# A change to a kernel

A Trainium2 kernel in raw Bass. Each change is traced through the code before it is run; then its result is given, and at the end why.

## The inputs

From the reference program:

~~~python
kernel_name = 'mk_gps_d1_gnn_r32_6e814c'
~~~

The reference program's inputs, by name, type and shape:

~~~text
x: float32 [3125, 256]
src: int32 [50000]
dst: int32 [50000]
L0_gnn_W: float32 [8, 256, 256]
L0_gnn_att_src: float32 [8, 256]
L0_gnn_att_dst: float32 [8, 256]
L0_gnn_bias_gat: float32 [8, 256]
L0_gnn_gate_weights: float32 [8]
L0_gnn_ln_gamma: float32 [256]
L0_gnn_ln_beta: float32 [256]
L0_gnn_Wo: float32 [256, 256]
L0_gnn_bo: float32 [256]
L0_mix_w_norm1: float32 [256]
L0_mix_w_qkv: float32 [256, 768]
L0_mix_w_out: float32 [256, 256]
L0_mix_b_out: float32 [256]
L0_mix_w_norm2: float32 [256]
L0_ffn_gate_w: float32 [256, 16]
L0_ffn_gate_b: float32 [16]
L0_ffn_w1: float32 [16, 256, 512]
L0_ffn_b1: float32 [16, 512]
L0_ffn_w2: float32 [16, 512, 256]
L0_ffn_b2: float32 [16, 256]
L0_ffn_gamma: float32 [256]
L0_ffn_beta: float32 [256]
~~~

## The kernel

This version passes the check below. Parts that the changes do not touch are left out, as marked.

~~~python
from contextlib import ExitStack
import concourse.bass as bass
from concourse import mybir
P = 128
N, D, H = 3125, 256, 8
KD = D // P
NT = -(-N // P)
NP = NT * P
LAST = N - (NT - 1) * P
NE = 50000
CHUNKS = -(-NE // P)
DW = P // H
WINDOWS = -(-N // DW)
STEPS = CHUNKS + WINDOWS - 1
G = 8
GROUPS = -(-STEPS // G)
SJ = -(-(GROUPS * G) // P)
SP_ = SJ * P
# ... lines 19 to 22 left out
QH = 8
HD = D // QH
# ... lines 25 to 30 stand in the diff
ALU = mybir.AluOpType
ACT = mybir.ActivationFunctionType
AX = mybir.AxisListType
ds = bass.ds
class Count:
    def __init__(self, sem, n=1):
        self.sem, self.n = sem, n
    def at(self, t, k=None):
        return t * self.n + (self.n if k is None else k)
def wait(eng, count, t, k=None):
    v = count.at(t, k)
    if not isinstance(v, int) or v > 0:
        eng.wait_ge(count.sem, v)
def pipeline(eng, n, stages, U=2, extra=2, between=None):
    L = max(lag for lag, _ in stages)
# ... lines 46 to 48 left out
        for lag, stage in stages:
# ... lines 50 to 60 left out
        for lag, stage in stages:
# ... lines 62 to 64 left out
def tile(T, t, lo, hi):
    return T[:, t, lo:hi] if isinstance(t, int) else T[:, ds(t, 1), lo:hi].rearrange("p t f -> p (t f)")
def col(T, t, n=1):
    return T[:, t * n:t * n + n] if isinstance(t, int) else T[:, ds(t * n, n)]
def row(T, t):
    return T[t * P:(t + 1) * P, :] if isinstance(t, int) else T[ds(t * P, P), :]
def at_row(ap):
    return bass.IndirectOffsetOnAxis(ap=ap, axis=0)
class Line:
    def __init__(self, sem):
        self.sem, self.n = sem, 0
    def on(self, eng):
        self.eng = eng
        return self
    def do(self, ins):
        ins.then_inc(self.sem, 1)
        self.n += 1
        self.eng.wait_ge(self.sem, self.n)
class Loads:
    def __init__(self, sem):
        self.sem, self.n = sem, 0
    def expect(self, n):
        self.n += n
    def wait(self, eng, but=0):
        eng.wait_ge(self.sem, 16 * (self.n - but))
def build(nc, a, out, dbg):
    with ExitStack() as top:
        def dram(name, shape, dt=F32):
            return nc.dram_tensor(name, shape, dt, kind="ExternalOutput" if dbg else "Internal").ap()
        def sb(name, shape, dt=F32, ctx=top):
            return ctx.enter_context(nc.sbuf_tensor(name, shape, dt))
        def ps(ctx, name, shape=(P, 512)):
            return ctx.enter_context(nc.psum_tensor(name, list(shape), F32))
        def sem(name):
            return top.enter_context(nc.semaphore(name))
# ... lines 100 to 108 stand in the diff
        o += 16 + SJ
# ... lines 110 to 119 stand in the diff
        node_ctx = ExitStack()
        xna = sb("xna", [P, NT, RW], ctx=node_ctx)
# ... lines 122 to 128 left out
        v_chain = Line(sem("v_chain"))
        consts = Loads(sem("consts_loaded"))
        moves = Loads(sem("sp_moved"))
        s_gate = sem("s_gate")
# ... lines 133 to 186 left out
                    sp.dma_start(cst[:, :], a["cst"][:, :]).then_inc(consts.sem, 16)
# ... lines 188 to 202 left out
                def _(pool):
                    pool.memset(xna[:, :, AS + H:RW], 0.0)
                    pool.memset(xna[:, :, ONE:ONE + 1], 1.0).then_inc(ones_in, 1)
                    pool.wait_ge(rows_ready, 1)
                    for j in range(SJ):
                        pool.indirect_dma_start(gsd[:, j, :, :].rearrange("p i n -> p (i n)"), None, a["src_dst"][:, :], at_row(rowc[:, 0, j:j + 1])).then_inc(s_gsd, 16)
                    pool.wait_ge(s_W, 32)
                    pool.wait_ge(s_att, 32)
                    for i in range(2):
                        pool.tensor_tensor(tmpW[:, 1 + i, :, :], W[:, 1, :, :], A[:, i, :, :], ALU.mult).then_inc(v_prod, 1)
# ... lines 213 to 405 left out
        with ExitStack() as ctx:
# ... lines 407 to 426 left out
            mdT = sb("mdT", [P, SJ, DW, 2, H], ctx=ctx)
            pA = ps(ctx, "pA", (P, 1024))
# ... lines 429 to 436 stand in the diff
            v_cw, cw_ps = sem("v_cw"), sem("cw_ps")
            consts.expect(5)
            s_rows = [sem(f"s_rows{c}") for c in range(U)]
            s_agg = [sem(f"s_agg{c}") for c in range(V2)]
            idx_in, masks, eqT_ps, eqT_sb = Count(sem("idx_in")), Count(sem("masks"), 3), Count(sem("eqT_ps")), Count(sem("eqT_sb"))
            adE_ps, scored, zT_ps, maxed = Count(sem("adE_ps")), Count(sem("scored"), 3), Count(sem("zT_ps")), Count(sem("maxed"), 5)
            exped, pT_ps, pw_in, prod, acced = Count(sem("exped"), 2), Count(sem("pT_ps")), Count(sem("pw_in")), Count(sem("prod"), G), Count(sem("acced"), G + 1)
            md_ps, md_sb = Count(sem("md_ps")), Count(sem("md_sb"))
            def md_bank(i):
                return (pA, pP)[i][:, 0:SJ * P]
            def half(g, c, r):
                return r * (U // V2) + c // V2
# ... lines 449 to 455 stand in the diff
                        wait(pool, prod, g - U)
                        wait(pool, idx_in, g)
                        pool.sem_inc(s_gate, 1)
                        for s in range(G):
                            pool.indirect_dma_start(rows[:, c, s, :], None, node_rows[:, :], at_row(idx[:, c, s:s + 1])).then_inc(s_rows[c], 16)
                    pipeline(pool, GROUPS, [(0, gather)], U, U)
                @block.vector
                def _(dve):
# ... lines 464 to 466 left out
                    def small_weights():
                        line = v_chain.on(dve)
                        consts.wait(dve)
                        for k in range(KD):
                            ins = dve.tensor_scalar(betaR[:, k, :], ones, gam[:, 1, k:k + 1], None, ALU.mult)
# ... lines 472 to 572 left out
                def _(pe):
# ... lines 574 to 599 left out
                    def product(lo, hi):
                        def stage(g, c, r):
                            if lo == 0:
                                wait(pe, pw_in, g)
                            for s in range(lo, hi):
                                if s >= 3:
                                    wait(pe, acced, g, s - 2)
                                elif not isinstance(g, int) or g > 0:
                                    wait(pe, acced, g - 1, G - 2 + s)
                                pe.matmul(pO[(c * G + s) % 3][:, 0:D + 1], pw[:, c % V2, s, :], rows[:, c, s, 0:D + 1], start=True, stop=True).then_inc(prod.sem, 1)
# ... lines 610 to 617 left out
                def _(sp):
                    sp.wait_ge(s_gad, 16 * SJ)
                    sp.dma_start(ad_step.rearrange("(j p) n -> p j n", p=P), gad[:, :, :]).then_inc(moves.sem, 16)
                    moves.wait(sp, 1)
                    sp.dma_start(adsd[:, :, :], ad_step.rearrange("(g s) (d h) -> (s d) g h", s=G, h=H)).then_inc(moves.sem, 16)
                    def store(g, c, r):
                        wait(sp, acced, g)
                        o8 = agg_rows[g * G:(g + 1) * G, :, :] if isinstance(g, int) else agg_rows[ds(g * G, G), :, :]
                        sp.dma_start(o8.rearrange("s p f -> p s f"), acc[:, c % V2, :, 0:D]).then_inc(s_agg[c % V2], 16)
                    sp.dma_start(WoT[:, :, :], a["WoT"].rearrange("(k p) n -> p k n", p=P)).then_inc(consts.sem, 16)
                    sp.dma_start(gam[:, 0, :], a["ln_gamma"][:, :]).then_inc(consts.sem, 16)
# ... lines 629 to 639 stand in the diff
                    moves.expect(1)
                    sp.dma_start(md_rows.rearrange("(j p d) m -> p j (d m)", p=P, d=DW), mdT[:, :, :, :, :].rearrange("p j d i h -> p j (d i h)")).then_inc(moves.sem, 16)
                    moves.wait(sp)
# ... lines 643 to 645 left out
        with ExitStack() as ctx:
            U = 4
# ... lines 648 to 652 left out
            on = sb("on", [P, 2, D], ctx=ctx)
# ... lines 654 to 665 left out
            pH = [ps(ctx, f"pH{c}") for c in range(2)]
# ... lines 667 to 672 left out
            with nc.Block() as block:
                @block.sync
                def _(sp):
# ... lines 676 to 748 left out
                def _(dve):
# ... lines 750 to 757 left out
                    def divide(t, c, r):
                        wait(dve, on_sb, t, 2)
                        for g in range(KD):
                            ins = dve.tensor_tensor(on[:, c % 2, g * P:(g + 1) * P].rearrange("p (b m) -> p b m", m=HD), z_of(c)[:, g, 0:P].rearrange("p (b m) -> p b m", m=HD),
                                                    rz[:, c % 2, QH + g * 4:QH + g * 4 + 4].unsqueeze(2).to_broadcast([P, 4, HD]), ALU.mult)
                        ins.then_inc(on_sb.sem, 1)
                    def residual(t, c, r):
# ... lines 765 to 795 left out
                    pipeline(dve, NT, [(0, z_sum), (4, rms_inverse), (0, z_inverse), (4, normed_sum), (0, divide), (4, with_x), (2, residual)], U, U, loops)
        with ExitStack() as ctx:
            lr = sb("lr", [P, 2], U32, ctx)
            AG = sb("AG", [P, 2, H, D], ctx=ctx)
            own = sb("own", [P, 2, H, D], ctx=ctx)
            aT = sb("aT", [P, 2, H * KD, P], ctx=ctx)
            betb = sb("betb", [P, D], ctx=ctx)
            gtw = sb("gtw", [P, KD, E], ctx=ctx)
# ... lines 804 to 809 stand in the diff
            yt = sb("yt", [P, 2, D], ctx=ctx)
            yT = sb("yT", [P, 2, KD, P], ctx=ctx)
            pA = [ps(ctx, f"pa{i}") for i in range(4)]
            pW, pG, pX, pY = ps(ctx, "pW_"), ps(ctx, "pG_"), ps(ctx, "pX_"), ps(ctx, "pY_")
            consts.expect(3)
            s_AG, s_xo = [sem(f"s_AG{c}") for c in range(2)], [sem(f"s_xo{c}") for c in range(2)]
# ... lines 816 to 821 stand in the diff
            r_sum, r_mom, r_std, r_inv, r_out = r_norm = norm_counts("res")
            y_sum, y_mom, y_std, y_inv, y_out = y_norm = norm_counts("y")
            with nc.Block() as block:
                @block.sync
                def _(sp):
                    sp.dma_start(betb[:, :], a["ffn_beta"].partition_broadcast(P)).then_inc(consts.sem, 16)
                    sp.dma_start(gtw[:, :, :], a["ffn_gate_w"].rearrange("(k p) n -> p k n", p=P)).then_inc(consts.sem, 16)
                    sp.dma_start(gtb[:, :], a["ffn_gate_b"].partition_broadcast(P)).then_inc(consts.sem, 16)
                    def store(t, c, r):
                        wait(sp, xo_in, t)
                        sp.dma_start(row(x2_rows, t), xo[:, c, :]).then_inc(s_xo[c], 16)
# ... lines 833 to 836 left out
                def _(pool):
                    def gather(t, c, r):
# ... lines 839 to 842 left out
                        pool.sem_inc(s_gate, 1)
                        pool.indirect_dma_start(AG[:, c, :, :].rearrange("p h f -> p (h f)"), None,
                                                agg_rows.rearrange("s (d h) f -> (s d) (h f)", h=H), at_row(lr[:, c:c + 1])).then_inc(s_AG[c], 16)
                    def with_bias(t, c, r):
                        wait(pool, r_sum, t - 2)
                        pool.tensor_tensor(xg[:, c, :], tile(xna, t, 0, D), gwb[:, :], ALU.add).then_inc(xg_in.sem, 1)
                    def with_beta(t, c, r):
                        if isinstance(t, int) and t == 0:
                            consts.wait(pool)
                        wait(pool, y_sum, t)
# ... lines 853 to 859 stand in the diff
                        wait(act, agg_in, t - 2)
                        wait(act, aT_ps, t - 2)
                        act.sem_inc(s_gate, 1)
                        for h in range(H):
                            ins = act.activation(own[:, c, h, :], tile(xna, t, 0, D), ACT.Copy, scale=al[:, 1, t, h:h + 1] if isinstance(t, int) else al[:, 1, ds(t, 1), h:h + 1].rearrange("p t h -> p (t h)"))
                        ins.then_inc(own_in.sem, 1)
                    def copy_a(t, c, r):
                        for i in range(2):
                            wait(act, aT_ps, t, 2 * i + 1)
                            wait(act, w_ps, t - 2)
                            act.activation(aT[:, c, 8 * i:8 * i + 4, :], pA[2 * i][:, :].rearrange("p (k f) -> p k f", k=4), ACT.Copy).then_inc(aT_a.sem, 1)
                    def root(i, counts):
                        def stage(t, c, r):
                            wait(act, counts[1], t)
                            act.activation(st[:, c, i, 7:8], st[:, c, i, 7:8], ACT.Sqrt, bias=eps[:, 0:1]).then_inc(counts[2].sem, 1)
                        return stage
                    def copy_n(t, c, r):
                        wait(act, nT_ps, t)
                        wait(act, g_ps, t - 2)
                        act.activation(nT[:, c, :, :], pX[:, 0:D].rearrange("p (k f) -> p k f", k=KD), ACT.Copy).then_inc(nT_sb.sem, 1)
                    def copy_y(t, c, r):
                        wait(act, yT_ps, t)
                        wait(act, lg_ps, t - 2)
                        act.activation(yT[:, c, :, :], pY[:, 0:D].rearrange("p (k f) -> p k f", k=KD), ACT.Copy).then_inc(yT_sb.sem, 1)
                    def keep_y(t, c, r):
# ... lines 885 to 891 stand in the diff
                    def turn_a(t, c, r):
                        wait(pe, agg_in, t)
# ... lines 894 to 899 left out
                    def weigh(lo, hi):
                        def stage(t, c, r):
# ... lines 902 to 911 left out
                    def turn_n(t, c, r):
# ... lines 913 to 917 left out
                    def project(t, c, r):
# ... lines 919 to 922 left out
                        mm.then_inc(g_ps.sem, 1)
# ... lines 924 to 938 stand in the diff
                        def stage(t, c, r):
                            if lo == 0:
                                dve.wait_ge(s_AG[c], (r + 1) * 16)
                                wait(dve, own_in, t)
                            for h in range(lo, hi):
                                ins = dve.scalar_tensor_tensor(out=own[:, c, h, :], in0=AG[:, c, h, :], scalar=al[:, 0, t, h:h + 1] if isinstance(t, int) else al[:, 0, ds(t, 1), h:h + 1].rearrange("p t h -> p (t h)"),
                                                               in1=own[:, c, h, :], op0=ALU.mult, op1=ALU.add)
                            if hi == H:
                                ins.then_inc(agg_in.sem, 1)
                        return stage
                    def copy_a(t, c, r):
# ... lines 950 to 953 left out
                    def residual(t, c, r):
# ... lines 955 to 958 left out
                    def node_out(t, c, r):
# ... lines 960 to 962 left out
                    def stats(i, counts):
                        def stage(t, c, r):
                            wait(dve, counts[0], t)
                            dve.sem_inc(s_gate, 1)
                            dve.bn_stats(st[:, c, i, 0:6], source(i, t, c)).then_inc(counts[1].sem, 1)
                        return stage
                    def moments(i, counts):
                        def stage(t, c, r):
                            wait(dve, counts[1], t, 1)
                            dve.sem_inc(s_gate, 1)
                            dve.bn_aggr(st[:, c, i, 6:8], st[:, c, i, 0:6]).then_inc(counts[1].sem, 1)
                        return stage
                    def inverse(i, counts):
                        def stage(t, c, r):
                            wait(dve, counts[2], t)
                            dve.reciprocal(st[:, c, i, 7:8], st[:, c, i, 7:8]).then_inc(counts[3].sem, 1)
                        return stage
                    def normalise(i, counts):
                        def stage(t, c, r):
                            wait(dve, counts[3], t)
                            if i:
                                wait(dve, yT_ps, t - 2)
                                wait(dve, y_kept, t - 2)
                            dve.tensor_scalar(yt[:, c, :] if i else res[:, c, :], source(i, t, c), st[:, c, i, 6:7], st[:, c, i, 7:8],
                                              ALU.subtract, ALU.mult).then_inc(counts[4].sem, 1)
# ... lines 988 to 1001 stand in the diff
        b1 = sb("b1", [P, E, FK], ctx=experts_ctx)
# ... lines 1003 to 1095 stand in the diff
            pH = [ps(ctx, f"pHe{c}") for c in range(2)]
            pY = [ps(ctx, f"pYe{c}") for c in range(2)]
            s_xe = [sem(f"s_xe{c}") for c in range(S3)]
            s_ye = [sem(f"s_ye{c}") for c in range(2)]
            xeT_ps, xeT_sb, w1_in, he_ps = (Count(sem(n)) for n in ("xeT_ps", "xeT_sb", "w1_in", "he_ps"))
            he_sb, ye_ps, ye_sb = (Count(sem(n)) for n in ("he_sb", "ye_ps", "ye_sb"))
            def nth(c, r, slots):
                return r * (U // slots) + c // slots
            def expert(eng, j):
                return eng.value_load(expert_of[0:1, j:j + 1] if isinstance(j, int) else expert_of[0:1, ds(j, 1)], min_val=0, max_val=E - 1)
            def of_expert(T, e, k):
                return T[:, ds(e, 1), k, :].rearrange("p e n -> p (e n)")
            with nc.Block() as block:
                @block.sync
# ... lines 1110 to 1116 stand in the diff
                    pe.wait_ge(s_we, 16 * (2 * E + 2))
                    def turn(j, c, r):
                        pe.wait_ge(s_xe[c % S3], (nth(c, r, S3) + 1) * 16)
                        wait(pe, xeT_sb, j - 2)
                        for k in range(KD):
                            mm = pe.transpose(pX[c % 2][:, k * P:(k + 1) * P], xe[:, c % S3, k * P:(k + 1) * P], ident)
                        mm.then_inc(xeT_ps.sem, 1)
                    def hidden(j, c, r):
                        wait(pe, w1_in, j)
                        wait(pe, xeT_sb, j)
# ... lines 1127 to 1133 stand in the diff
                        wait(pe, he_sb, j)
                        wait(pe, ye_sb, j - 2)
                        pe.sem_inc(s_gate, 1)
                        for f in range(FK):
                            mm = pe.matmul(pY[c % 2][:, 0:D], hT[:, c % 2, f, :], of_expert(w2, e, f), start=(f == 0), stop=(f == FK - 1))
                        mm.then_inc(ye_ps.sem, 1)
                    pipeline(pe, TILES, [(1, hidden), (0, turn), (2, output)], U, S3)
                @block.scalar
                def _(act):
                    act.wait_ge(s_we, 16 * (2 * E + 2))
                    def relu(j, c, r):
# ... lines 1145 to 1148 left out
                        for f in range(FK):
                            ins = act.activation(hT[:, c % 2, f, :], pH[c % 2][:, f * P:(f + 1) * P], ACT.Relu,
                                                 bias=b1[:, ds(e, 1), f:f + 1].rearrange("p e f -> p (e f)"))
                        ins.then_inc(he_sb.sem, 1)
                    pipeline(act, TILES, [(0, relu)], U, S3)
                @block.vector
                def _(dve):
                    dve.wait_ge(s_we, 16 * (2 * E + 2))
                    def copy_x(j, c, r):
                        wait(dve, xeT_ps, j)
                        wait(dve, he_ps, j - 2)
# ... lines 1160 to 1168 stand in the diff
                        if not isinstance(j, int) or j >= 2:
                            dve.wait_ge(s_ye[c % 2], nth(c, r, 2) * 16)
                        dve.sem_inc(s_gate, 1)
                        dve.tensor_tensor(ye[:, c % 2, :], pY[c % 2][:, 0:D], b2[:, ds(e, 1), :].rearrange("p e n -> p (e n)"), ALU.add).then_inc(ye_sb.sem, 1)
                    pipeline(dve, TILES, [(0, copy_x), (0, take_w1), (2, add_b2)], U, S3)
                @block.gpsimd
                def _(pool):
                    def store(j, c, r):
                        wait(pool, ye_sb, j)
                        pool.sem_inc(s_gate, 1)
                        pool.dma_start(row(ys_rows, j), ye[:, c % 2, :]).then_inc(s_ye[c % 2], 16)
                    pipeline(pool, TILES, [(0, store)], U, S3)
                    for c in range(2):
                        pool.wait_ge(s_ye[c], 16 * (TILES // 2))
        experts_ctx.close()
        with ExitStack() as ctx:
            U = 4
# ... lines 1186 to 1195 left out
            o_in = Count(sem("o_fin"), 2)
            def nth(c, r):
                return r * (U // 2) + c // 2
            with nc.Block() as block:
                @block.gpsimd
                def _(pool):
                    for t in range(NT):
                        wait(pool, v_in, t - U)
                        for k in range(2):
                            pool.indirect_dma_start(g[:, t % U, k, :], None, ys_rows[:, :], at_row(slot[:, k, t:t + 1])).then_inc(s_g[t % U], 16)
                @block.scalar
                def _(act):
                    def std(t, c, r):
                        wait(act, v_mom, t)
                        act.activation(sf[:, c, 7:8], sf[:, c, 7:8], ACT.Sqrt, bias=eps[:, 0:1]).then_inc(v_sd.sem, 1)
                    pipeline(act, NT, [(0, std)], U, U)
                @block.vector
                def _(dve):
                    consts.wait(dve)
                    def add_expert(k):
                        def stage(t, c, r):
                            if k == 0:
                                dve.wait_ge(s_g[c], (r + 1) * 32)
                            else:
                                wait(dve, v_in, t, 1)
                            w = wts[:, k, t:t + 1] if isinstance(t, int) else wts[:, k, ds(t, 1)]
                            dve.scalar_tensor_tensor(out=v[:, c, :], in0=g[:, c, k, :], scalar=w, in1=v[:, c, :] if k else tile(y_all, t, 0, D), op0=ALU.mult, op1=ALU.add).then_inc(v_in.sem, 1)
                        return stage
                    def stats(t, c, r):
                        wait(dve, v_in, t)
                        dve.sem_inc(s_gate, 1)
                        dve.bn_stats(sf[:, c, 0:6], v[:, c, :]).then_inc(v_mom.sem, 1)
                    def moments(t, c, r):
                        wait(dve, v_mom, t, 1)
                        dve.sem_inc(s_gate, 1)
                        dve.bn_aggr(sf[:, c, 6:8], sf[:, c, 0:6]).then_inc(v_mom.sem, 1)
                    def inverse(t, c, r):
                        wait(dve, v_sd, t)
                        dve.reciprocal(sf[:, c, 7:8], sf[:, c, 7:8]).then_inc(v_inv.sem, 1)
# ... lines 1235 to 1246 left out
                def _(sp):
# ... lines 1248 to 1251 left out
                    def store(t, c, r):
                        wait(sp, o_in, t)
                        sp.dma_start(row(out, t), o[:, c % 2, :]).then_inc(s_out[c % 2], 16)
# ... lines 1255 to 1257 left out
def constants():
    import numpy as np
    p = np.arange(P)
    same_step = (p[:, None] // DW == np.arange(G)[None, :]).repeat(H, axis=1)
    same_window = p[:, None] % (P // DW) == p[None, :] // DW
# ... lines 1263 to 1269 stand in the diff
    g = {k: np.asarray(v) for k, v in inputs.items()}
    x = np.zeros((NP, D), g["x"].dtype)
    x[:N] = g["x"]
    src = np.zeros((CHUNKS * P,), g["src"].dtype)
    dst = np.full((CHUNKS * P,), DST_PAD, g["dst"].dtype)
    src[:NE], dst[:NE] = g["src"], g["dst"]
    a = {"x": x, "src_dst": np.concatenate([src.reshape(CHUNKS, P), dst.reshape(CHUNKS, P)], axis=1), "cst": constants(),
# ... lines 1277 to 1298 left out
~~~

## The check

Each version is built for the chip and then run in the instruction-level simulator with its race detector on. The run must end, and the outputs must be finite and agree with the reference within bounds. A version can fail by a data race, a semaphore race, a deadlock, NaN or inf, wrong values, a read of memory that it has not written, or a refusal by the build. The simulator fills memory that was never written with NaN and refuses most reads of bytes that still belong to an earlier tile.

## Change 1, to the kernel above

~~~diff
--- before.py
+++ after.py
@@ -25,6 +25,7 @@
 E, F, FK = 16, 512, 512 // P
 TILES = 2 * NP // P + E
 SLOTS = TILES * P
+REC = 2 * E + 4
 LN_EPS, RMS_EPS, ATT_EPS = 1e-5, 1e-6, 1e-6
 F32, BF16 = mybir.dt.float32, mybir.dt.bfloat16
 I32, U32 = mybir.dt.int32, mybir.dt.uint32
@@ -100,9 +101,9 @@
         node_rows = dram("node_rows", (NP, RW))
         ad_rows = dram("ad_rows", (NP, H))
         x2_rows = dram("x2_rows", (NP, D))
-        xs_rows, ys_rows = dram("xs_rows", (max(TILES, GROUPS) * P, D)), dram("ys_rows", (SLOTS, D))
+        xs_rows, ys_rows = dram("xs_rows", (E * NP + P, D)), dram("ys_rows", (SLOTS, D))
         agg_rows = dram("agg_rows", (GROUPS * G, P, D))
-        cst = sb("cst", [P, 4 * P + 16 + SJ + 2 * NT + 1 + G * H])
+        cst = sb("cst", [P, 4 * P + 16 + SJ + 2 * NT + 1 + G * H + 2 * E])
         ident, tri, ones, same_win = (cst[:, i * P:(i + 1) * P] for i in range(4))
         o = 4 * P
         iota16, step_no = cst[:, o:o + 16], cst[:, o + 16:o + 16 + SJ]
@@ -110,10 +111,13 @@
         tile_win, dst_no = cst[:, o:o + 2 * NT].rearrange("p (j t) -> p j t", t=NT), cst[:, o + 2 * NT:o + 2 * NT + 1]
         o += 2 * NT + 1
         same_step = cst[:, o:o + G * H].rearrange("p (s h) -> p s h", h=H)
+        o += G * H
+        from_end, part_row = cst[:, o:o + E], cst[:, o + E:o + 2 * E]
         eps = sb("eps", [P, 3])
         last_row = sb("last_row", [P, NT], U32)
         last_step = sb("last_step", [P, 2], U32)
-        lg = sb("lg", [P, NT, E])
+        picks = sb("picks", [P, NT, REC])
+        used = sb("used", [P, E])
         both_y = sb("qT_y", [P, NT * D])
         qT = both_y.rearrange("p (k n) -> p k n", k=KD)
         y_all = both_y.rearrange("p (t f) -> p t f", f=D)
@@ -429,8 +433,6 @@
             pP = ps(ctx, "pP", (P, 1024))
             pO = [ps(ctx, f"pO{i}") for i in range(3)]
             pM = ps(ctx, "pM")
-            zero = sb("zero", [P, D], ctx=ctx)
-            zero_in, s_zero = sem("zero_in"), sem("s_zero")
             bg = sb("bg", [P, H, D], ctx=ctx)
             gam = sb("gam", [P, 2, KD], ctx=ctx)
             betaR = sb("betaR", [P, KD, P], ctx=ctx)
@@ -449,7 +451,6 @@
             with nc.Block() as block:
                 @block.gpsimd
                 def _(pool):
-                    pool.memset(zero[:, :], 0.0).then_inc(zero_in, 1)
                     for j in range(SJ):
                         pool.indirect_dma_start(gad[:, j, :], None, ad_rows.rearrange("(w d) h -> w (d h)", d=DW), at_row(rowc[:, 1, j:j + 1])).then_inc(s_gad, 16)
                     def gather(g, c, r):
@@ -629,11 +630,7 @@
                     sp.dma_start(gam[:, 1, :], a["ln_beta"][:, :]).then_inc(consts.sem, 16)
                     sp.dma_start(bob[:, :], a["bo"].partition_broadcast(P)).then_inc(consts.sem, 16)
                     sp.dma_start(bg[:, :, :], a["bias_gat"].partition_broadcast(P)).then_inc(consts.sem, 16)
-                    sp.wait_ge(zero_in, 1)
-                    def clear(g, c, r):
-                        sp.dma_start(row(xs_rows, g), zero[:, :]).then_inc(s_zero, 16)
-                    pipeline(sp, GROUPS, [(0, store), (0, clear)], U, U)
-                    sp.wait_ge(s_zero, 16 * GROUPS)
+                    pipeline(sp, GROUPS, [(0, store)], U, U)
                     for c in range(V2):
                         sp.wait_ge(s_agg[c], 16 * len(range(c, GROUPS, V2)))
                     wait(sp, md_sb, 1)
@@ -804,6 +801,14 @@
             gtb = sb("gtb", [P, E], ctx=ctx)
             xg = sb("xg", [P, 2, D], ctx=ctx)
             xo = sb("xo", [P, 2, D], ctx=ctx)
+            lgt = sb("lgt", [P, 2, 2, E], ctx=ctx)
+            tk = sb("tk", [P, 2, 2, E], ctx=ctx)
+            last = sb("last_equal", [P, 2, 2], ctx=ctx)
+            both = sb("both", [P, 2, E], ctx=ctx)
+            pick = sb("pick", [P, 2, REC], ctx=ctx)
+            prod2 = sb("prod2", [P, 2, 2, E], ctx=ctx)
+            slot_x = sb("slot_x", [P, 2, 2], U32, ctx)
+            ysc = sb("ysc", [P, 2, D], ctx=ctx)
             res = sb("res", [P, 2, D], ctx=ctx)
             st = sb("st", [P, 2, 2, 8], ctx=ctx)
             nT = sb("nT", [P, 2, KD, P], ctx=ctx)
@@ -816,6 +821,8 @@
             lr_in, own_in, agg_in, aT_ps = Count(sem("lr_in")), Count(sem("own_in")), Count(sem("agg_in")), Count(sem("aT_ps"), 4)
             aT_a, aT_v, w_ps = Count(sem("aT_a"), 2), Count(sem("aT_v"), 2), Count(sem("w_ps"))
             nT_ps, nT_sb, g_ps, yT_ps, yT_sb = (Count(sem(n)) for n in ("nT_ps", "nT_sb", "g_ps", "yT_ps", "yT_sb"))
+            s_scat = [sem(f"s_scat{c}") for c in range(2)]
+            picked, rank_ps, placed, pick_kept, y_moved = Count(sem("picked"), 10), Count(sem("rank_ps")), Count(sem("placed"), 5), Count(sem("pick_kept")), Count(sem("y_moved"))
             lg_ps, lg_in, xg_in, xo_in, y_kept = (Count(sem(n)) for n in ("lg_ps", "lg_in", "xg_in", "xo_in", "y_kept"))
             def norm_counts(name):
                 return [Count(sem(name + "_sum")), Count(sem(name + "_mom"), 2), Count(sem(name + "_std")), Count(sem(name + "_inv")), Count(sem(name + "_out"))]
@@ -853,7 +860,20 @@
                         if not isinstance(r, int) or r > 0:
                             pool.wait_ge(s_xo[c], r * 16)
                         pool.tensor_tensor(xo[:, c, :], tile(x2, t, 0, D), betb[:, :], ALU.add).then_inc(xo_in.sem, 1)
-                    pipeline(pool, NT, [(0, gather), (3, with_bias), (6, with_beta)])
+                    def scatter(t, c, r):
+                        wait(pool, y_kept, t)
+                        if not isinstance(r, int) or r > 0:
+                            pool.wait_ge(s_scat[c], r * 32)
+                        pool.sem_inc(s_gate, 1)
+                        pool.tensor_copy(ysc[:, c, :], tile(y_all, t, 0, D)).then_inc(y_moved.sem, 1)
+                        wait(pool, placed, t)
+                        wait(pool, y_moved, t)
+                        pool.sem_inc(s_gate, 1)
+                        for k in range(2):
+                            pool.indirect_dma_start(xs_rows[:, :], at_row(slot_x[:, c, k:k + 1]), ysc[:, c, :], None).then_inc(s_scat[c], 16)
+                    pipeline(pool, NT, [(0, gather), (3, with_bias), (6, with_beta), (9, scatter)])
+                    for c in range(2):
+                        pool.wait_ge(s_scat[c], 32 * len(range(c, NT, 2)))
                 @block.scalar
                 def _(act):
                     def own_rows(t, c, r):
@@ -885,7 +905,11 @@
                         wait(act, y_out, t)
                         act.sem_inc(s_gate, 1)
                         act.activation(tile(y_all, t, 0, D), yt[:, c, :], ACT.Copy).then_inc(y_kept.sem, 1)
-                    pipeline(act, NT, [(4, root(0, r_norm)), (5, root(1, y_norm)), (2, copy_a), (4, copy_n), (5, keep_y), (5, copy_y), (0, own_rows)])
+                    def keep_pick(t, c, r):
+                        wait(act, placed, t)
+                        act.sem_inc(s_gate, 1)
+                        act.activation(tile(picks, t, 0, REC), pick[:, c, :], ACT.Copy).then_inc(pick_kept.sem, 1)
+                    pipeline(act, NT, [(9, keep_pick), (4, root(0, r_norm)), (5, root(1, y_norm)), (2, copy_a), (4, copy_n), (5, keep_y), (5, copy_y), (0, own_rows)])
                 @block.tensor
                 def _(pe):
                     consts.wait(pe)
@@ -924,15 +948,21 @@
                     def turn_y(t, c, r):
                         wait(pe, y_out, t)
                         wait(pe, lg_in, t - 1)
+                        wait(pe, placed, t - 3, 2)
                         for k in range(KD):
                             mm = pe.transpose(pY[:, k * P:(k + 1) * P], yt[:, c, k * P:(k + 1) * P], ident)
                         mm.then_inc(yT_ps.sem, 1)
+                    def rank(t, c, r):
+                        wait(pe, picked, t)
+                        wait(pe, lg_in, t + 1 if isinstance(t, int) and t == NT - 2 else t)
+                        pe.matmul(pY[:, D + E:D + 2 * E], tri, both[:, c, :], start=True, stop=True)
+                        pe.matmul(pY[:, D + 2 * E:D + 3 * E], ones, both[:, c, :], start=True, stop=True).then_inc(rank_ps.sem, 1)
                     def gate(t, c, r):
                         wait(pe, yT_sb, t)
                         for k in range(KD):
                             mm = pe.matmul(pY[:, D:D + E], yT[:, c, k, :], gtw[:, k, :], start=(k == 0), stop=(k == KD - 1))
                         mm.then_inc(lg_ps.sem, 1)
-                    pipeline(pe, NT, [(2, turn_a), (6, gate), (3, weigh(0, 2)), (4, turn_n), (5, turn_y), (3, weigh(2, 4)), (4, project)])
+                    pipeline(pe, NT, [(2, turn_a), (6, gate), (8, rank), (3, weigh(0, 2)), (4, turn_n), (5, turn_y), (3, weigh(2, 4)), (4, project)])
                 @block.vector
                 def _(dve):
                     def neighbours(lo, hi):
@@ -988,14 +1018,63 @@
                         return stage
                     def logits(t, c, r):
                         wait(dve, lg_ps, t)
-                        dve.tensor_tensor(tile(lg, t, 0, E), pY[:, D:D + E], gtb[:, :], ALU.add).then_inc(lg_in.sem, 1)
-                    pipeline(dve, NT, [(4, residual), (5, node_out), (4, stats(0, r_norm)), (5, stats(1, y_norm)), (4, moments(0, r_norm)), (5, moments(1, y_norm)),
-                                       (1, neighbours(0, 3)), (4, inverse(0, r_norm)), (5, inverse(1, y_norm)), (4, normalise(0, r_norm)), (5, normalise(1, y_norm)),
-                                       (6, logits), (2, copy_a), (1, neighbours(3, H))])
+                        dve.tensor_tensor(lgt[:, c, 0, :], pY[:, D:D + E], gtb[:, :], ALU.add).then_inc(lg_in.sem, 1)
+                    def top(i):
+                        def stage(t, c, r):
+                            one_hot = lambda k: pick[:, c, k * E:(k + 1) * E]
+                            value = lambda k: pick[:, c, 2 * E + 2 + k:2 * E + 3 + k]
+                            k, step = (i // 5, i % 5) if i < 4 or i > 4 else (0, 4)
+                            if i == 0:
+                                wait(dve, lg_in, t)
+                                wait(dve, pick_kept, t - 2)
+                            wait(dve, picked, t, i)
+                            if step == 0:
+                                ins = dve.tensor_reduce(value(k), lgt[:, c, k, :], AX.X, ALU.max)
+                            elif step == 1:
+                                ins = dve.scalar_tensor_tensor(out=tk[:, c, 0, :], in0=lgt[:, c, k, :], scalar=value(k), in1=from_end, op0=ALU.is_equal, op1=ALU.mult)
+                            elif step == 2:
+                                ins = dve.tensor_reduce(last[:, c, k:k + 1], tk[:, c, 0, :], AX.X, ALU.max)
+                            elif step == 3:
+                                ins = dve.tensor_scalar(one_hot(k), from_end, last[:, c, k:k + 1], None, ALU.is_equal)
+                            elif k == 0:
+                                ins = dve.scalar_tensor_tensor(out=lgt[:, c, 1, :], in0=one_hot(0), scalar=-3e38, in1=lgt[:, c, 0, :], op0=ALU.mult, op1=ALU.add)
+                            else:
+                                wait(dve, rank_ps, t - 1)
+                                ins = dve.tensor_tensor(both[:, c, :], one_hot(0), one_hot(1), ALU.add)
+                            ins.then_inc(picked.sem, 1)
+                        return stage
+                    def place(i):
+                        def stage(t, c, r):
+                            wait(dve, placed, t, i)
+                            if i == 0:
+                                wait(dve, rank_ps, t)
+                                wait(dve, placed, t - 1)
+                                ins = dve.tensor_tensor(tk[:, c, 1, :], pY[:, D + E:D + 2 * E], used[:, :], ALU.add)
+                            elif i == 1:
+                                ins = dve.tensor_tensor(used[:, :], pY[:, D + 2 * E:D + 3 * E], used[:, :], ALU.add)
+                            elif i == 2:
+                                ins = dve.tensor_tensor(prod2[:, c, :, :], tk[:, c, 1, :].unsqueeze(1).to_broadcast([P, 2, E]),
+                                                        pick[:, c, 0:2 * E].rearrange("p (k e) -> p k e", k=2), ALU.mult)
+                            elif i == 3:
+                                ins = dve.tensor_reduce(pick[:, c, 2 * E:2 * E + 2], prod2[:, c, :, :], AX.X, ALU.add)
+                            else:
+                                if not isinstance(r, int) or r > 0:
+                                    dve.wait_ge(s_scat[c], r * 32)
+                                ins = dve.tensor_scalar(slot_x[:, c, :], pick[:, c, 2 * E:2 * E + 2], 0.0, None, ALU.add)
+                            ins.then_inc(placed.sem, 1)
+                        return stage
+                    v_chain.on(dve).do(dve.tensor_copy(used[:, :], part_row))
+                    T, L = [(7, top(i)) for i in range(10)], [(8, place(i)) for i in range(5)]
+                    pipeline(dve, NT, [(4, residual), (5, node_out), (6, logits), L[0], (4, stats(0, r_norm)), L[1], (5, stats(1, y_norm)), T[0],
+                                       (4, moments(0, r_norm)), L[2], (5, moments(1, y_norm)), T[1], (1, neighbours(0, 1)), T[2], (1, neighbours(1, 2)), L[3],
+                                       (4, inverse(0, r_norm)), T[3], (5, inverse(1, y_norm)), (1, neighbours(2, 3)), (4, normalise(0, r_norm)), T[4],
+                                       (5, normalise(1, y_norm)), L[4], (2, copy_a), T[5], (1, neighbours(3, 4)), T[6], (1, neighbours(4, 5)), T[7],
+                                       (1, neighbours(5, 6)), T[8], (1, neighbours(6, 7)), T[9], (1, neighbours(7, H))])
         node_ctx.close()
         slot = sb("slot", [P, 2, NT], U32)
         wts = sb("wts", [P, 2, NT])
         expert_of = sb("expert_of", [1, TILES], I32)
+        row_of = sb("row_of", [1, TILES], I32)
         experts_ctx = ExitStack()
         w1 = sb("w1", [P, E, KD, F], ctx=experts_ctx)
         w2 = sb("w2", [P, E, FK, D], ctx=experts_ctx)
@@ -1003,93 +1082,79 @@
         b2 = sb("b2", [P, E, D], ctx=experts_ctx)
         s_we = sem("s_we")
         with ExitStack() as ctx:
-            iota = iota16.unsqueeze(1).to_broadcast([P, NT, E])
-            O = sb("O", [P, 3, NT, E], ctx=ctx)
-            T = sb("T", [P, 2, NT, E], ctx=ctx)
-            m = sb("m", [P, 6, NT], ctx=ctx)
-            cn = sb("cn", [P, E, NT], ctx=ctx)
-            keep = sb("keep", [P, E, NT], ctx=ctx)
-            pairs = sb("pairs", [P, E, NT], ctx=ctx)
+            m = sb("m", [P, 3, NT], ctx=ctx)
+            T = sb("T", [P, NT, 2, E], ctx=ctx)
+            sy = sb("sy", [P, NT, 2], ctx=ctx)
             te = sb("te", [P, 4, E], ctx=ctx)
             ti = sb("ti", [P, E], I32, ctx)
-            tj = sb("tj", [1, TILES, E + 1], ctx=ctx)
+            tj = sb("tj", [1, 2, TILES, E], ctx=ctx)
+            tv = sb("tv", [1, 4, TILES], ctx=ctx)
             jn = sb("jn", [1, TILES], ctx=ctx)
-            pR, pC = ps(ctx, "pR"), ps(ctx, "pC")
-            a_rt, rt_ps, slots_in, s_sc = sem("a_rt"), sem("rt_ps"), sem("slots_in"), sem("s_sc")
-            m_in, o_in = sem("m_in"), sem("o_in")
+            free_row = sb("free_row", [1, E], I32, ctx)
+            zero = sb("zero", [P, D], ctx=ctx)
+            a_rt, m_in, free_in, zero_in = sem("a_rt"), sem("m_in"), sem("free_in"), sem("zero_in")
             consts.expect(1)
+            moves.expect(E)
             with nc.Block() as block:
                 @block.sync
                 def _(sp):
                     sp.dma_start(jn[:, :], a["tile_no"][:, :]).then_inc(consts.sem, 16)
                     sp.dma_start(b1[:, :, :], a["ffn_b1"][:, :, :]).then_inc(s_we, 16)
                     sp.dma_start(b2[:, :, :], a["ffn_b2"].partition_broadcast(P)).then_inc(s_we, 16)
+                    sp.wait_ge(zero_in, 1)
+                    sp.wait_ge(free_in, 1)
+                    for e in range(E):
+                        first = sp.value_load(free_row[0:1, e:e + 1], min_val=0, max_val=E * NP)
+                        sp.dma_start(xs_rows[ds(first, P), :], zero[:, :]).then_inc(moves.sem, 16)
+                    moves.wait(sp)
                     for e in range(E):
                         sp.dma_start(w1[:, e, :, :], a["ffn_w1"][e, :, :].rearrange("(k p) f -> p k f", p=P)).then_inc(s_we, 16)
                         sp.dma_start(w2[:, e, :, :], a["ffn_w2"][e, :, :].rearrange("(k p) f -> p k f", p=P)).then_inc(s_we, 16)
                 @block.vector
                 def _(dve):
                     line = v_chain.on(dve)
-                    line.do(dve.memset(keep[:, :, :], 1.0))
-                    dve.memset(keep[:, :, 0:1], 0.0)
-                    left = lg
-                    for k in range(2):
-                        line.do(dve.tensor_reduce(m[:, k, :], left[:, :, :], AX.X, ALU.max))
-                        line.do(dve.tensor_tensor(T[:, 0, :, :], left[:, :, :], m[:, k, :].unsqueeze(2).to_broadcast([P, NT, E]), ALU.not_equal))
-                        line.do(dve.scalar_tensor_tensor(out=T[:, 0, :, :], in0=T[:, 0, :, :], scalar=float(E), in1=iota, op0=ALU.mult, op1=ALU.add))
-                        line.do(dve.tensor_reduce(m[:, 2, :], T[:, 0, :, :], AX.X, ALU.min))
-                        line.do(dve.tensor_tensor(O[:, k, :, :], iota, m[:, 2, :].unsqueeze(2).to_broadcast([P, NT, E]), ALU.is_equal))
-                        if k == 0:
-                            line.do(dve.scalar_tensor_tensor(out=T[:, 1, :, :], in0=O[:, 0, :, :], scalar=-3e38, in1=lg[:, :, :], op0=ALU.mult, op1=ALU.add))
-                            left = T[:, 1, :, :]
-                    dve.tensor_tensor(m[:, 3, :], m[:, 1, :], m[:, 0, :], ALU.subtract).then_inc(m_in, 1)
-                    dve.tensor_tensor(O[:, 2, :, :], O[:, 0, :, :], O[:, 1, :, :], ALU.add).then_inc(o_in, 1)
-                    dve.wait_ge(a_rt, 1)
-                    line.do(dve.tensor_scalar(m[:, 4, :], m[:, 3, :], 1.0, None, ALU.add))
-                    line.do(dve.reciprocal(wts[:, 0, :], m[:, 4, :]))
-                    line.do(dve.tensor_tensor(wts[:, 1, :], wts[:, 0, :], m[:, 3, :], ALU.mult))
-                    dve.wait_ge(rt_ps, 2)
-                    line.do(dve.tensor_copy(pairs[:, :, :], pC[:, 0:NT * E].rearrange("p (t e) -> p e t", e=E)))
-                    line.do(dve.tensor_tensor_scan(cn[:, :, :].rearrange("p e t -> p (e t)"), keep[:, :, :].rearrange("p e t -> p (e t)"), pairs[:, :, :].rearrange("p e t -> p (e t)"), 0.0, ALU.mult, ALU.add))
-                    line.do(dve.tensor_scalar(ti[:, :], cn[:, :, NT - 1], float(P - 1), None, ALU.add))
+                    line.do(dve.tensor_copy(free_row[:, :], used[0:1, :]))
+                    dve.sem_inc(free_in, 1)
+                    line.do(dve.tensor_tensor(te[:, 0, :], used[:, :], part_row, ALU.subtract))
+                    line.do(dve.tensor_scalar(ti[:, :], te[:, 0, :], float(P - 1), None, ALU.add))
                     line.do(dve.tensor_scalar(ti[:, :], ti[:, :], 7, None, ALU.arith_shift_right))
                     line.do(dve.tensor_copy(te[:, 0, :], ti[:, :]))
                     line.do(dve.tensor_tensor_scan(te[:, 1, :], ones[:, 0:E], te[:, 0, :], 0.0, ALU.mult, ALU.add))
                     line.do(dve.tensor_tensor(te[:, 2, :], te[:, 1, :], te[:, 0, :], ALU.subtract))
                     line.do(dve.tensor_scalar(te[:, 2, :], te[:, 2, :], float(P), None, ALU.mult))
-                    line.do(dve.tensor_tensor(T[:, 0, 1:, :], cn[:, :, 0:NT - 1].rearrange("p e t -> p t e"), pR[:, E:NT * E].rearrange("p (t e) -> p t e", e=E), ALU.add))
-                    line.do(dve.tensor_copy(T[:, 0, 0:1, :], pR[:, 0:E].rearrange("p (t e) -> p t e", e=E)))
-                    line.do(dve.tensor_tensor(T[:, 0, :, :], T[:, 0, :, :], te[:, 2, :].unsqueeze(1).to_broadcast([P, NT, E]), ALU.add))
-                    for k in range(2):
-                        line.do(dve.tensor_tensor(T[:, 1, :, :], T[:, 0, :, :], O[:, k, :, :], ALU.mult))
-                        line.do(dve.tensor_reduce(m[:, 5, :], T[:, 1, :, :], AX.X, ALU.add))
-                        dve.tensor_copy(slot[:, k, :], m[:, 5, :]).then_inc(slots_in, 1)
+                    line.do(dve.tensor_tensor(te[:, 2, :], te[:, 2, :], part_row, ALU.subtract))
                     consts.wait(dve)
-                    line.do(dve.tensor_tensor(tj[:, :, 0:E], te[0:1, 1, :].unsqueeze(1).to_broadcast([1, TILES, E]), jn[:, :].unsqueeze(2).to_broadcast([1, TILES, E]), ALU.is_le))
-                    line.do(dve.tensor_reduce(tj[:, :, E], tj[:, :, 0:E], AX.X, ALU.add))
-                    line.do(dve.tensor_scalar(expert_of[:, :], tj[:, :, E], float(E - 1), None, ALU.min))
+                    line.do(dve.tensor_tensor(tj[:, 0, :, :], te[0:1, 1, :].unsqueeze(1).to_broadcast([1, TILES, E]), jn[:, :].unsqueeze(2).to_broadcast([1, TILES, E]), ALU.is_le))
+                    line.do(dve.tensor_tensor(tj[:, 1, :, :], tj[:, 0, :, :], te[0:1, 0, :].unsqueeze(1).to_broadcast([1, TILES, E]), ALU.mult))
+                    line.do(dve.tensor_reduce(tv[:, 0:2, :], tj[:, :, :, :], AX.X, ALU.add))
+                    line.do(dve.tensor_scalar(expert_of[:, :], tv[:, 0, :], float(E - 1), None, ALU.min))
+                    line.do(dve.tensor_tensor(tv[:, 1, :], jn[:, :], tv[:, 1, :], ALU.subtract))
+                    line.do(dve.tensor_scalar(tv[:, 2, :], tv[:, 0, :], float(E), float(P), ALU.is_lt, ALU.mult))
+                    line.do(dve.tensor_tensor(tv[:, 1, :], tv[:, 1, :], tv[:, 2, :], ALU.mult))
+                    line.do(dve.tensor_scalar(tv[:, 3, :], tv[:, 0, :], float(E - 1), float(NP), ALU.min, ALU.mult))
+                    line.do(dve.tensor_tensor(row_of[:, :], tv[:, 1, :], tv[:, 3, :], ALU.add))
+                    line.do(dve.tensor_tensor(T[:, :, :, :], picks[:, :, 0:2 * E].rearrange("p t (k e) -> p t k e", k=2),
+                                              te[:, 2, :].unsqueeze(1).unsqueeze(1).to_broadcast([P, NT, 2, E]), ALU.mult))
+                    line.do(dve.tensor_reduce(sy[:, :, :], T[:, :, :, :], AX.X, ALU.add))
+                    line.do(dve.tensor_tensor(slot[:, :, :].rearrange("p k t -> p t k"), sy[:, :, :], picks[:, :, 2 * E:2 * E + 2], ALU.add))
+                    dve.tensor_tensor(m[:, 0, :], picks[:, :, 2 * E + 3], picks[:, :, 2 * E + 2], ALU.subtract).then_inc(m_in, 1)
+                    dve.wait_ge(a_rt, 1)
+                    line.do(dve.tensor_scalar(m[:, 1, :], m[:, 0, :], 1.0, None, ALU.add))
+                    line.do(dve.reciprocal(wts[:, 0, :], m[:, 1, :]))
+                    line.do(dve.tensor_tensor(wts[:, 1, :], wts[:, 0, :], m[:, 0, :], ALU.mult))
                 @block.scalar
                 def _(act):
                     act.wait_ge(m_in, 1)
-                    act.activation(m[:, 3, :], m[:, 3, :], ACT.Exp).then_inc(a_rt, 1)
-                @block.tensor
-                def _(pe):
-                    pe.wait_ge(o_in, 1)
-                    pe.matmul(pR[:, 0:NT * E], tri, O[:, 2, :, :].rearrange("p t e -> p (t e)"), start=True, stop=True).then_inc(rt_ps, 1)
-                    pe.matmul(pC[:, 0:NT * E], ones, O[:, 2, :, :].rearrange("p t e -> p (t e)"), start=True, stop=True).then_inc(rt_ps, 1)
+                    act.activation(m[:, 0, :], m[:, 0, :], ACT.Exp).then_inc(a_rt, 1)
                 @block.gpsimd
                 def _(pool):
-                    for k in range(2):
-                        pool.wait_ge(slots_in, k + 1)
-                        for t in range(NT):
-                            pool.indirect_dma_start(xs_rows[:, :], at_row(slot[:, k, t:t + 1]), y_all[:, t, :], None).then_inc(s_sc, 16)
-                    pool.wait_ge(s_sc, 2 * 16 * NT)
+                    pool.memset(zero[:, :], 0.0).then_inc(zero_in, 1)
         with ExitStack() as ctx:
             U = 6
             S3 = 3
             xe = sb("xe", [P, S3, D], ctx=ctx)
             xeT = sb("xeT", [P, 2, KD, P], ctx=ctx)
-            w1e = sb("w1e", [P, 2, KD, F], ctx=ctx)
+            w1e = sb("w1e", [P, S3, KD, F], ctx=ctx)
             hT = sb("hT", [P, 2, FK, P], ctx=ctx)
             ye = sb("ye", [P, 2, D], ctx=ctx)
             pX = [ps(ctx, f"pXe{c}") for c in range(2)]
@@ -1110,7 +1175,8 @@
                 def _(sp):
                     def load(j, c, r):
                         wait(sp, xeT_ps, j - S3)
-                        sp.dma_start(xe[:, c % S3, :], row(xs_rows, j)).then_inc(s_xe[c % S3], 16)
+                        first = sp.value_load(row_of[0:1, j:j + 1] if isinstance(j, int) else row_of[0:1, ds(j, 1)], min_val=0, max_val=E * NP - P)
+                        sp.dma_start(xe[:, c % S3, :], xs_rows[ds(first, P), :]).then_inc(s_xe[c % S3], 16)
                     pipeline(sp, TILES, [(0, load)], U, S3)
                 @block.tensor
                 def _(pe):
@@ -1127,7 +1193,7 @@
                         wait(pe, he_sb, j - 2)
                         for f in range(FK):
                             for k in range(KD):
-                                mm = pe.matmul(pH[c % 2][:, f * P:(f + 1) * P], w1e[:, c % 2, k, f * P:(f + 1) * P], xeT[:, c % 2, k, :], start=(k == 0), stop=(k == KD - 1))
+                                mm = pe.matmul(pH[c % 2][:, f * P:(f + 1) * P], w1e[:, c % S3, k, f * P:(f + 1) * P], xeT[:, c % 2, k, :], start=(k == 0), stop=(k == KD - 1))
                         mm.then_inc(he_ps.sem, 1)
                     def output(j, c, r):
                         e = expert(pe, j)
@@ -1160,9 +1226,9 @@
                         dve.tensor_copy(xeT[:, c % 2, :, :], pX[c % 2][:, 0:D].rearrange("p (k f) -> p k f", k=KD)).then_inc(xeT_sb.sem, 1)
                     def take_w1(j, c, r):
                         e = expert(dve, j)
-                        wait(dve, he_ps, j - 2)
+                        wait(dve, he_ps, j - S3)
                         dve.sem_inc(s_gate, 1)
-                        dve.tensor_copy(w1e[:, c % 2, :, :], w1[:, ds(e, 1), :, :].rearrange("p e k f -> p (e k) f")).then_inc(w1_in.sem, 1)
+                        dve.tensor_copy(w1e[:, c % S3, :, :], w1[:, ds(e, 1), :, :].rearrange("p e k f -> p (e k) f")).then_inc(w1_in.sem, 1)
                     def add_b2(j, c, r):
                         e = expert(dve, j)
                         wait(dve, ye_ps, j)
@@ -1263,7 +1329,8 @@
     window_in_tile = (np.arange(2)[None, :, None] * P + p[:, None, None]) // (P // DW) == np.arange(NT)[None, None, :]
     window_in_tile = window_in_tile.reshape(P, 2 * NT)
     parts = [np.eye(P), p[:, None] < p[None, :], np.ones((P, P)), same_window, np.tile(np.arange(16), (P, 1)),
-             p[:, None] + P * np.arange(SJ)[None, :], window_in_tile, (p % DW)[:, None], same_step]
+             p[:, None] + P * np.arange(SJ)[None, :], window_in_tile, (p % DW)[:, None], same_step,
+             np.tile(E - np.arange(E), (P, 1)), np.tile(NP * np.arange(E), (P, 1))]
     return np.concatenate([np.asarray(x, np.float32) for x in parts], axis=1)
 def lay_out(inputs):
     import numpy as np
~~~

### Trace

1. Hunks in order.
 - Constants: `REC = 2 * E + 4` = 36.
 - DRAM and top SBUF: `xs_rows` grows to `E*NP + P` = 51328 rows. `cst` gains 32 columns (`from_end`, `part_row`). `picks` [P,25,36] and `used` [P,16] replace `lg`.
 - Aggregation block: `zero`, `zero_in`, `s_zero` and the clear stage go.
 - Node block: new `lgt`, `tk`, `last`, `both`, `pick`, `prod2`, `slot_x`, `ysc`; semaphores `s_scat`, `picked`(10), `rank_ps`, `placed`(5), `pick_kept`, `y_moved`. New stages are Pool `scatter` (lag 9), ACT `keep_pick` (9), PE `rank` (8, bank `pY`), DVE `top` (7) and `place` (8).
 - Routing block: rewritten to produce `row_of`, `slot`, `wts` and cleared tails; no PE or PSUM.
 - Expert block: `w1e` has three slots; `load` uses `row_of`.
 - `constants()`: two more parts.

2. Sizes: N=3125 gives NT=25 and NP=3200. TILES=66, STEPS=586, GROUPS=74, SJ=5. The `cst` width is 512+16+5+50+1+64+32 = 680. The parts list has the same widths, with `from_end` = 16-e and `part_row` = 3200e. It closes.

3. Ranking. `tri` is p<q, so its matmul counts earlier partitions. `used` starts at `part_row` by `v_chain.on(dve).do(...)`. `place(0)` gives used+rank, then `place(1)` adds the `ones` total. For t=0 an expert's first token gets row 3200e. Values stay below 2^24. Ties select the largest `from_end`, hence the first index. Masking by -3e38 gives the second choice. Values are right.

4. Are the small buffers reused safely? `top(0)` of t waits `pick_kept, t - 2`, guarding `pick`. `both` is rewritten at i=9 after `wait(dve, rank_ps, t - 1)`. `slot_x` waits `s_scat[c]` at r*32: t=2 needs 32, both scatters of t=0. `ysc` has the same guard before the Pool copy, and `wait(pool, y_moved, t)` precedes the scatter. Every `top` and `place` step waits the previous count, e.g. 10t+i. These close.

5. Could the waits form a cycle? At DVE iteration i, `L[0]` needs `rank_ps` of i-8, which PE issues in iteration i after `gate(i-6)`. Gate needs `yT_sb` of i-6, issued by ACT in iteration i-1. `turn_y(i-5)` needs `placed` of i-8 at 2, and rank(i-8) precedes it on PE. T[9] for t=i-7 needs rank(i-8), also available. ACT's `keep_pick(i-9)` needs placed from DVE iteration i-1. In the tail the semaphores needed belong to real indices. No cycle appears, assuming stages run as t=i-lag; the body of `pipeline` is left out, but its other uses fit that.

6. Next, bank `pY`. Transposes write columns 0:256, `gate` 256:272, `rank` 272:304, all in one 2 KiB bank. Readers are ACT `copy_y`, DVE `logits`, and DVE `place(0)` and `place(1)`. The Trainium skill's PSUM page says two engines touching one bank and quadrant together collide even at disjoint columns, so guards must go by bank.
 - `turn_y(t)` waits `lg_in, t - 1` and `placed, t - 3, 2`. The last rank issued is t-3, so both DVE readers have finished.
 - `gate(t)` waits `yT_sb, t`, so ACT has finished; the DVE readers were covered by `turn_y(t)`.
 - `copy_y` and `logits` are separated through `turn_y` and `gate`.

7. Does `rank(t)` have a bank guard against `logits`? PE order is `(2, turn_a), (6, gate), (8, rank)`. In iteration t+8, `gate(t+2)` posts `lg_ps` and `rank(t)` comes directly after. It waits `picked, t` (10t+10) and `lg_in, t` (t+1). The last DVE reader enabled is `logits(t+2)`, whose completion is `lg_in` = t+3.
 - t=0: PE iteration 8 runs gate(2), then rank(0) after picked 10 and lg_in 1. logits(2) is DVE iteration 8, following `residual(4)` and `node_out(3)`, and waits only `lg_ps` = 3.
 - t=12: rank(12) needs lg_in 13, while logits(14) needs only lg_ps 15.
 - t=22: rank(22) against logits(24), same hole.
 - t=23: no gate follows, and the special case waits lg_in 25. t=24 waits lg_in 25. The tail is closed.

8. Might another edge order rank(t) with logits(t+2)? T[9] of t sits in DVE iteration t+7, before logits(t+2), so `picked` does not cover that read. In the other direction, logits would have to wait for rank: `rank_ps, t` is first awaited by `L[0]`, listed after `(6, logits)`. The most `node_out(t+3)` could need is projection t+3, issued in PE iteration t+7, before rank(t). `residual(t+4)` has its waits left out; it feeds the normalisation that `turn_n(t+4)` and `project(t+4)` consume, so those cannot be its inputs. No printed line orders the pair. When PE is held at gate(t+2), rank's matmuls and the logits read are released at the same moment. When DVE is behind, rank starts after T[9] and normally finishes first, so overlap depends on timing while the missing order does not.

9. Remaining places. The clear loop writes 128 rows from `used[0]`; the largest first row is 51200, and 51200+128 = 51328 fits. Pool's last waits cover the scatters of 13 and 12 tiles per parity, so scatters land before the clears. `free_in` follows the waited copy, `zero_in` the memset. `moves.wait(sp)` includes the 16 clears before the block ends. Partial tiles need at most 127 tail rows; clearing would reach the next expert only if one expert held over 3072 nodes.

10. `tv[0]` counts experts ending at or before j, `tv[1]` sums their tiles. Hence `row_of` = (j-start)*128 + 3200e, and surplus tiles read row 48000, written by scatter or clear. `slot` = 128*start - 3200e + stored row, the matching row. In `slot`, the (k e) dims of `picks` are contiguous and the broadcast dims have step 0. `w1e` with c%3 and U=6 is guarded by `he_ps, j - S3`.

11. Space: expert-block growth is 4096 + 2000 + 128 + 64 + 264 = 6552 bytes. The printed buffers there come to roughly 204 KB against about 212,800 bytes; the complete total cannot be formed. Nothing shows an overflow. PSUM in the node block stays at eight banks.

12. Weighing: arithmetic, slot reuse, DRAM reads and progress all hold on the printed lines. The one open fault is `rank(t)` writing bank `pY` with `logits(t+2)` reading it, unordered from t=0 on. The bytes are disjoint, so this turns on bank-level checking, and the usual timing may separate them; that leaves real room for a pass. The forecast is a data race on the `pY` bank.

Verdict before the run: it fails with a data race (chance of passing: 45 in 100).

### Result

The version failed with a data race.

~~~text
PsumBankConflict: PSUM bank conflict (core 0): DVE READ(pY_) and the earlier PE WRITE(pY_) both use PSUM bank 7, partitions 0-31, and nothing orders them: the earlier instruction is PE instruction #2627 and engine DVE is only synchronized with PE instructions through #2625.
Prior Instruction I-7210 :  PE Matmult out=[dt.float32@pY__set+288:[[512, 128], [1, 16]]] in=[dt.float32@both_set:[[32, 128], [1, 16]], dt.float32@cst_set+256:[[680, 128], [1, 128]]] start_tensor_calc=True stop_tensor_calc=True tile_size=(128, 128) tile_position=(0, 0)  update:S[rank_ps]++1
Current Instruction I-7989 : DVE TensorTensor wait:S[lg_ps]>=3 out=[dt.float32@lgt_set:[[64, 128], [1, 16]]] in=[dt.float32@pY__set+256:[[512, 128], [1, 16]], dt.float32@gtb_set:[[16, 128], [1, 16]]] op=AluOpType.add  update:S[lg_in]++1
~~~

## Trying a fix

Step 7 found it at t=0: the prior Matmult, signalling `rank_ps`, is `rank(0)`; the DVE instruction, waiting `lg_ps` at 3, is `logits(2)`. Bank 7 is `pY_`, columns 288 and 256. `rank(t)` must await `lg_in` for t+2, clamped to the last tile.

~~~diff
--- before.py
+++ after.py
@@ -955,5 +955,5 @@
                     def rank(t, c, r):
                         wait(pe, picked, t)
-                        wait(pe, lg_in, t + 1 if isinstance(t, int) and t == NT - 2 else t)
+                        wait(pe, lg_in, min(t + 2, NT - 1) if isinstance(t, int) else t + 2)
                         pe.matmul(pY[:, D + E:D + 2 * E], tri, both[:, c, :], start=True, stop=True)
                         pe.matmul(pY[:, D + 2 * E:D + 3 * E], ones, both[:, c, :], start=True, stop=True).then_inc(rank_ps.sem, 1)
~~~

`gate(t+2)` precedes `rank(t)` on PE, and `logits(t+2)` precedes `L[0]` on DVE, so the new wait should not close a cycle; `turn_y(t+3)` already needed the same count in that iteration. The clamp keeps t=23 and t=24 at 25. Place reads are ordered by `turn_y` or, in the tail, by `picked`. The left-out waits of `residual` and `node_out`, and the later blocks the first fault hid, are the remaining risks; a pass is likelier than not. Chance of passing: 76 in 100.

The patched version passed the check.

The pass confirms that the longer `lg_in` wait orders the pair and closes no cycle; the patched version was not run on a chip. The patch cures the fault. The forecast's comparison with `turn_y(t+3)` holds up to t=21; for t=22 there is no `turn_y(25)`, and `rank(22)` newly waits for `logits(24)`, which needs only `gate(24)`, issued before it on PE. "must await" is too strong: `logits(t)` could wait for `rank_ps` of t-2 instead. The forecast names the left-out waits of `residual` and `node_out` as a risk.

## Why change 1 failed

The rule is per bank and 32-partition quadrant, whatever the columns; it stands on the Trainium skill's PSUM page, and the check applies it. Before the change `gate` was the last PE writer of `pY` for a tile, and `turn_y` waited `lg_in, t - 1` before the next write, so no matmul could meet a `logits` read.

A run on a chip could go wrong too: the Trainium skill says a TensorE write overlapping a VectorE read in one bank and quadrant raises `PSUM_COLLISION` and mostly gives the reader wrong data. Whether the two would overlap in time here was not tested on a chip.

The trace in hindsight. The forecast was right, and by the true cause. Steps 7 and 8 decided it: step 7 named the pair and step 8 found no ordering edge. Both hold.

Recounted: the `cst` row of 680, the 6552 bytes, the scatters of 13 and 12 tiles, and `picked` at 10t+10 all hold.

Step 8 rested partly on left-out waits of `residual` and `node_out`, and step 5 on the left-out body of `pipeline`. The result settles step 12's doubt about disjoint bytes and timing: the checker asks for an order per bank. The race stopped the first run, so that run confirmed nothing of steps 3 and 10. The patched version ran to the end and agreed with the reference, which supports their arithmetic for the inputs checked, and the space and progress of steps 11 and 5.

To carry over. When a new matmul is put into spare columns of a PSUM bank that already has writers and readers, check it against every other engine's access to that bank in the same 32-partition quadrants, including readers released by an earlier matmul of a later tile in the same pipeline trip.
